# A change to a kernel

A Trainium2 kernel in raw Bass. Each change is traced through the code before it is run; then its result is given, and at the end why.

## The inputs

The reference program's inputs, by name, type and shape:

~~~text
L0_attn_hidden_states: float32 [4, 512, 512]
L0_attn_Wq: float32 [512, 2048]
L0_attn_Wk: float32 [512, 2048]
L0_attn_Wv: float32 [512, 2048]
L0_attn_Wo: float32 [2048, 512]
L0_attn_bo: float32 [512]
L0_ffn_gate_w: float32 [8, 512]
L0_ffn_gate_proj_w: float32 [8, 256, 512]
L0_ffn_up_proj_w: float32 [8, 256, 512]
L0_ffn_down_proj_w: float32 [8, 512, 256]
L0_c: float32 [4, 512]
L0_wmod: float32 [512, 3072]
L1_attn_W_in: float32 [1024, 512]
L1_attn_W_out: float32 [512, 1024]
L1_attn_A_theta: float32 [2, 512, 16]
L1_attn_B_real: float32 [2, 512, 16]
L1_attn_B_imag: float32 [2, 512, 16]
L1_attn_C_real: float32 [2, 512, 16]
L1_attn_C_imag: float32 [2, 512, 16]
L1_attn_norm_w: float32 [512]
L1_ffn_w_gate: float32 [512, 2048]
L1_ffn_w_up: float32 [512, 2048]
L1_ffn_w_down: float32 [2048, 512]
L1_c: float32 [4, 512]
L1_wmod: float32 [512, 3072]
~~~

## The kernel

This version passes the check below. Parts that the changes do not touch are left out, as marked.

~~~python
from contextlib import ExitStack
import concourse.bass as bass
from concourse import mybir
F32 = mybir.dt.float32
F32R = mybir.dt.float32r
BF16 = mybir.dt.bfloat16
I32 = mybir.dt.int32
U32 = mybir.dt.uint32
ALU = mybir.AluOpType
ACT = mybir.ActivationFunctionType
AX_X = mybir.AxisListType.X
P = 128
NB = 4
S = 512
H = 512
NT = S // P
NC = H // P
GA = 8
GE = 8
GD = 4
HD = 64
VW = 2 * HD + 2
DS = 16
# ... lines 24 to 26 left out
HI, LO = 0, 1
# ... lines 28 to 34 stand in the diff
def layernorms(stage, g, b):
# ... lines 36 to 43 stand in the diff
def ln_index(k, b):
# ... lines 45 to 50 stand in the diff
    return {1: 2, 3: 3}.get(b) if stage == "C" else None
def tail_of(stage, g, b):
    if b > 0:
        return (stage, g, b - 1) if stage != "C" else None
    if isinstance(g, int) and g == 0:
# ... lines 56 to 62 stand in the diff
                tail, ln = tail_of(stage, g, b), layernorms(stage, g, b)
                parts = [("tail", *tail)] if tail else []
                if ln:
# ... lines 66 to 74 stand in the diff
                    n += 1
# ... lines 76 to 81 stand in the diff
    if isinstance(g, int):
        return RING[("tail", stage, g, b)]
    return g * (NB * NT) + (RING[("tail", stage, 1, b)] - NB * NT)
def ring_before(stage, g, b):
    tail = tail_of(stage, g, b)
# ... lines 87 to 108 left out
def build(nc, x_in, wa, wbe, wdn, winout, coef, cT, wmod0, wmod1, gwT, bo, norm_w, out, rows_d):
    with ExitStack() as ctx:
        def sb(name, shape, dt=F32):
            return ctx.enter_context(nc.sbuf_tensor(name, shape, dt))
        def sem(name):
            return ctx.enter_context(nc.semaphore(name))
        x = sb("x", [P, NB * NT, H])
        hT = sb("hT", [P, 2, NC, NB * S], F32R)
        stage = sb("stage", [P, 2, 1024])
        tmp = sb("tmp", [P, 2, S])
        row = sb("row", [P, 2, H])
        xn = sb("xn", [P, NT, H])
        ident = sb("ident", [P, P])
        modc = sb("modc", [P, 4, 2, NC, NB])
        scT = sb("scT", [P, 2, NC, NB])
        cTs = sb("cTs", [P, 2, NC, NB])
# ... lines 125 to 142 left out
        def shared(makers):
            outs = []
            for maker in makers:
                with ExitStack() as part:
                    outs.append(maker(lambda name, shape, dt=F32: part.enter_context(
                        nc.sbuf_tensor(name, shape, dt))))
            return outs
# ... lines 150 to 161 stand in the diff
                    a("bor", [P, H]))
        def over_b(a):
            return (a("sg", [P, 2, S]), a("pr", [P, 2, S]), a("ab", [P, 2, 2, S], F32R),
                    a("Wd", [P, 2, 2, 512], F32R), a("crow", [P, 3, H]), a("sqj", [P, S], BF16),
# ... lines 166 to 172 stand in the diff
        wq = W1b[:, 0:2048].rearrange("p (s c n) -> p s c n", s=2, c=NC)
        wo = W1b[:, 2048:4096].rearrange("p (s c n) -> p s c n", s=2, c=2)
        gu = W2[:, :].rearrange("p (i s u c n) -> p i s u c n", i=2, s=2, u=2, c=NC)
        M = W1b[:, :].rearrange("p (s c n) -> p s c n", s=2, c=NC)
        gud = [w[:, :].rearrange("p (r s u c n) -> p r s u c n", r=2, s=2, u=2, c=NC) for w in (W1a, W1b)]
        wdd = W2[:, :].rearrange("p (s r n) -> p s r n", s=2, r=4)
        yn = [ct[:, 0, :], ct[:, 1, :], sg[:, 0, :], sg[:, 1, :]]
        def xn_of(k, b):
# ... lines 181 to 204 stand in the diff
        aconst = sem("stage_a_constants")
        pchain = sem("prologue_chain")
        stage_full = [sem(f"stage_full{i}") for i in range(2)]
        split_hi = sem("split_hi")
        split_done = sem("split_done")
        row_full = [sem(f"row_full{i}") for i in range(2)]
        crow_full = [sem(f"crow_full{i}") for i in range(3)]
        ring_full = sem("ring_full")
        ring_read = sem("ring_read")
        ring_done = sem("ring_done")
# ... lines 215 to 261 left out
        block = ctx.enter_context(nc.Block())
# ... lines 263 to 277 stand in the diff
                sp.dma_start(stage[:, j % 2, 0:size], src).then_inc(stage_full[j % 2], 16)
            def wa_slice(g, j):
                raw(g * NSA + j, j, wa[bass.ds(g, 1), :, j, :].rearrange("a p n -> p (a n)"), 1024)
# ... lines 281 to 283 left out
                raw(n, j, wbe[bass.ds(e, 1), :, off:off + size].rearrange("a p n -> p (a n)"), size)
# ... lines 285 to 310 stand in the diff
                    wb_slice(0, 1)
            def m_load(n):
                if n >= 4:
                    sp.wait_ge(m_used, n - 3)
                else:
                    sp.wait_ge(pj_full, 6 * NB * GA)
                sp.dma_start(mstage[:, n % 4, :], winout[n % 8]).then_inc(m_loaded[n % 4], 16)
# ... lines 318 to 343 left out
            def store(b):
                sp.wait_ge(ring_done, RING[("tail", "D", GD - 1, b)] + NT)
                sp.dma_start(out[b].rearrange("(t p) n -> p t n", p=P),
                             x[:, b * NT:(b + 1) * NT, :]).then_inc(out_stored, 16)
# ... lines 348 to 354 stand in the diff
            def mm3(o, lhs, rhs, start, stop, **kw):
                pe.matmul(o, lhs(HI), rhs(HI), start=start, stop=False, **kw)
# ... lines 357 to 362 left out
            def ring_slot(n, par):
                if not (isinstance(n, int) and n < 2):
                    pe.wait_ge(ring_read, n - 1)
                return TAIL[par]
# ... lines 367 to 369 left out
            def ln_transposes(ln, half):
                if ln is None:
                    return
                k, b = ln
                if half == 0:
                    pe.wait_ge(xn_ready, ln_index(k, b) + 1)
                for i in range(2):
                    n, c = RING[("ln", k, b, half)] + i, 2 * half + i
                    o = ring_slot(n, n % 2)
                    for t in range(NT):
                        last = pe.transpose(o[:, t * P:(t + 1) * P], xn_of(k, b)[:, t, c * P:(c + 1) * P], ident[:, :])
                    last.then_inc(ring_full, 1)
            def need_h(k, b):
                pe.wait_ge(ring_done, ln_end(k, b))
            def router(b):
# ... lines 385 to 388 left out
                for t in range(NT):
                    for c in range(NC):
                        last = mm3(o[:, t * 8:(t + 1) * 8], hcol(c, b, t), lambda s, c=c: gw[:, s, c, :],
                                   c == 0, c == NC - 1)
                last.then_inc(ring_full, 1)
            def extras(stage_, g, b):
# ... lines 395 to 428 stand in the diff
                if b == 0:
                    pe.wait_ge(split_done, g * NSA + 4)
                for t in range(NT):
                    o = ring_slot(n0 + t, par_of("A", g, b, t))
                    for c in range(2):
                        last = mm3(o[:, :], lambda h, c=c: ot[:, h, c, t * P:(t + 1) * P],
                                   lambda h, c=c: wo[:, h, c, :], c == 0, c == 1)
                    last.then_inc(ring_full, 1)
            def tails(stage_, g, b):
                tail = tail_of(stage_, g, b)
# ... lines 439 to 441 left out
                {"A": tail_a, "B": tail_b, "D": tail_d}[tail[0]](tail[1], tail[2], n0)
# ... lines 443 to 448 stand in the diff
                        pe.wait_ge(aconst, 1)
                if b == 0:
                    pe.wait_ge(split_done, g * NSA + 2)
                def accumulate(t):
# ... lines 453 to 455 left out
                    for pair in range(2):
                        last = mm3(bank[4][:, pair * VW:(pair + 1) * VW],
# ... lines 458 to 460 left out
                    last.then_inc(kvmm, 1)
                for t in range(NT):
                    if not (first and b == 0 and t < 2):
                        pe.wait_ge(pj_lo, s * 6 + (t - 1))
                    for c in range(NC):
                        last = mm3(bank[t % 2][:, :], hcol(c, b, t), lambda h, c=c: wkv[:, h, c, :],
                                   c == 0, c == NC - 1)
# ... lines 468 to 473 stand in the diff
                    pe.wait_ge(pj_lo, s * 6 + (3 + pair))
                    for c in range(NC):
                        last = mm3(bank[pair][:, :], lambda h, c=c: wq[:, h, c, pair * P:(pair + 1) * P],
                                   hrow(c, b), c == 0, c == NC - 1)
# ... lines 478 to 487 stand in the diff
                    for pair in range(2):
                        mm3(bank[banks[pair]][:, :], lambda h: kvb[:, h, pair, kind, :],
                            lambda h: qt[:, h, pair, :], True, True).then_inc(nn_full, 1)
# ... lines 491 to 591 left out
        @block.scalar
# ... lines 593 to 601 stand in the diff
                    prev = {"B": ("A", GA - 1), "D": ("B", GE - 1)}[stage_]
                    act.wait_ge(ring_read, RING[("tail", *prev, b + 2)] + NT)
                elif b >= 2:
                    act.wait_ge(ring_read, ring_at(stage_, g, b - 2) + NT)
                elif isinstance(g, int):
                    act.wait_ge(ring_read, RING[("tail", stage_, g - 1, b + 2)] + NT)
                else:
                    act.wait_ge(ring_read, g * (NB * NT) + (RING[("tail", stage_, 1, b + 2)] - 2 * NB * NT + NT))
                act.dma_start(row[:, b % 2, :], rows_d[kind, b, :].partition_broadcast(P)) \
                    .then_inc(row_full[b % 2], 16)
# ... lines 612 to 614 left out
            def split_a(g, j):
                dst = (W1a[:, 0:1024], W1a[:, 1024:2048], W1b[:, 0:1024], W1b[:, 2048:3072])[j]
                wsplit(g * 32 + 16 * (j // 2 + 1), j, dst, 1024)
            def split_b(e, j):
                dst = (W2[:, 0:1024], W2[:, 2048:3072], Wd[:, HI, 0, :], Wd[:, HI, 1, :])[j]
                wsplit(e * 32 + (8 * BASE_B + 16 * (j // 2 + 1)), j, dst, (1024, 1024, 512, 512)[j])
            def split_d(g, j):
                w = (W1a, W1a, W1b, W1b)[j] if j < 4 else None
                dst = w[:, (j % 2) * 2048:(j % 2) * 2048 + 1024] if j < 4 else \
                    W2[:, (j - 4) * 1024:(j - 3) * 1024]
                wsplit(g * 48 + (8 * BASE_D + 16 * (j // 2 + 1)), j, dst, 1024)
            def ln_out(ln, half):
                if ln is None:
# ... lines 628 to 635 stand in the diff
                    n, c = n0 + i, 2 * half + i
                    act.wait_ge(ring_full, n + 1)
                    if n >= 2:
                        act.wait_ge(ring_done, n - 1)
                    act.activation(tmp[:, n % 2, :], TAIL[n % 2][:, :], ACT.Identity,
                                   scale=modc[:, k, 1, c, b:b + 1], bias=modc[:, k, 0, c, b:b + 1]) \
                        .then_inc(ring_read, 1)
                    act.wait_ge(ring_read, n + 1)
# ... lines 644 to 648 left out
            def extras(stage_, g, b):
                rt = routed(stage_, g, b)
                if rt is not None:
                    router(rt)
            def pro():
# ... lines 654 to 673 stand in the diff
            def gated_rows(stage_, g, b):
# ... lines 675 to 680 left out
            def out_hi(s, pair):
                act.wait_ge(o_num, s * 2 + (pair - 1))
                act.activation(ot[:, HI, pair, :], bank[6 + pair][:, :], ACT.Copy).then_inc(o_hi, 1)
            def step_a(g, b):
# ... lines 685 to 691 stand in the diff
                        act.wait_ge(kvmm, s * 4 + (t - 1))
# ... lines 693 to 696 left out
                if b == 3 and not last:
# ... lines 698 to 703 stand in the diff
                    out_hi(s, 0)
                    out_hi(s, 1)
                for pair in range(2):
                    act.wait_ge(pj_full, s * 6 + (5 + pair))
# ... lines 708 to 715 stand in the diff
                kv = bank[4][:, 0:2 * VW].rearrange("p (a n) -> p a n", a=2)
                for lo in (0, HD):
                    q = slice(lo, lo + HD)
# ... lines 719 to 731 stand in the diff
                load_row("B", e, b)
                if first and b == 0:
                    for pair in range(2):
                        out_hi(NB * GA, pair)
                    act.wait_ge(kvmm, NT * NB * GA)
# ... lines 737 to 835 left out
        def _(dve):
            def link(ins, sem_, count):
                ins.then_inc(sem_, 1)
                dve.wait_ge(sem_, count)
            chain = {"ln": 0, "p": 0, "rt": 0}
            def seq(ins, which):
                chain[which] += 1
                link(ins, {"ln": ln_chain, "p": pchain, "rt": rt_chain}[which], chain[which])
            def take(n, par, after_act=False):
                if after_act:
                    dve.wait_ge(ring_read, n)
                dve.wait_ge(ring_full, n + 1)
                if not (isinstance(n, int) and n < 2):
                    dve.wait_ge(ring_done, n - 1)
# ... lines 850 to 853 left out
                    seq(dve.tensor_tensor(na[:, :], ve[:, :], rstd[:, :], ALU.mult), "ln")
# ... lines 855 to 858 left out
            def ln_stats(k, b, tiles):
                if 0 in tiles:
                    if k == 0:
                        dve.wait_ge(x_in_s[b], 16)
                    elif k == 3:
                        dve.wait_ge(c_add, NT * (b + 1))
                        dve.wait_ge(pq_add, NT * (b + 1))
                    else:
                        prev = {1: ("A", GA - 1), 2: ("B", GE - 1)}[k]
                        dve.wait_ge(ring_done, RING[("tail", *prev, b)] + NT)
                for t in tiles:
                    last = dve.bn_stats(st6[:, t, :], x[:, b * NT + t, :])
                seq(last, "ln")
                for t in tiles:
                    last = dve.bn_aggr(mv[:, t, :], st6[:, t, :])
                seq(last, "ln")
            def ln_rstd():
                seq(dve.tensor_scalar(ve[:, :], mv[:, :, 1], EPS, None, ALU.add), "ln")
                inv_sqrt()
            def ln_apply(k, b):
                n = ln_index(k, b)
                if n > 0:
                    dve.wait_ge(ring_full, ln_end((n - 1) // NB, (n - 1) % NB))
                if (k, b) in ((2, 1), (3, 0)):
                    dve.wait_ge(pq_add, NT * (b if b else 2))
                for t in range(NT):
                    last = dve.tensor_scalar(xn_of(k, b)[:, t, :], x[:, b * NT + t, :], mv[:, t, 0:1], rstd[:, t:t + 1],
                                             ALU.subtract, ALU.mult)
                last.then_inc(xn_ready, 1)
# ... lines 888 to 927 left out
                    router(rt)
# ... lines 929 to 990 stand in the diff
                    if NT - 1 in tiles:
                        ln_rstd()
            def tail_evac(stage_, g, b, t):
                tail = tail_of(stage_, g, b) if stage_ != "end" else ("D", GD - 1, 3)
# ... lines 995 to 1026 left out
            def out_lo(s, pair):
                dve.wait_ge(o_hi, s * 2 + (pair - 1))
                dve.tensor_tensor(ot[:, LO, pair, :], bank[6 + pair][:, :],
# ... lines 1030 to 1035 stand in the diff
                    dve.scalar_tensor_tensor(out=kt[:, t % 2, LO, :], in0=bank[t % 2][:, 0:256], scalar=0.0,
                                             in1=kt[:, t % 2, HI, :].bitcast(F32), op0=ALU.max, op1=ALU.subtract)
                    dve.tensor_tensor(vt[:, t % 2, LO, :, 0:P],
                                      bank[t % 2][:, 256:512].rearrange("p (a n) -> p a n", a=2),
                                      vt[:, t % 2, HI, :, 0:P].bitcast(F32), ALU.subtract).then_inc(pj_lo, 1)
                    if tail_of("A", g, b):
                        if t == 0:
# ... lines 1043 to 1061 stand in the diff
                    q = slice(lo, lo + HD)
                    dve.tensor_tensor(kvb[q, LO, :, 0, q], kv[q, :, q], kvb[q, HI, :, 0, q].bitcast(F32),
                                      ALU.subtract)
# ... lines 1065 to 1071 stand in the diff
                    if tail_of("A", g, b):
                        dve.wait_ge(o_num, s * 2)
# ... lines 1074 to 1079 stand in the diff
                dve.wait_ge(split_done, n)
                dve.tensor_tensor(W2[:, i * 2048 + 1024:(i + 1) * 2048], stage[:, i, :],
                                  W2[:, i * 2048:i * 2048 + 1024].bitcast(F32), ALU.subtract) \
                    .then_inc(split_done, 1)
# ... lines 1084 to 1129 left out
                seq(dve.tensor_scalar(ve[:, :], ssum[:, :], 1.0 / H, EPS_RMS, ALU.mult, ALU.add), "ln")
# ... lines 1131 to 1199 left out
        def _(pool):
# ... lines 1201 to 1207 left out
            def split_a(g, j):
                w, at = ((W1a, 0), (W1a, 1024), (W1b, 0), (W1b, 2048))[j]
                off = (2048, 2048, 1024, 1024)[j]
                wsplit(g * NSA + j, j, w[:, at + off:at + off + 1024], w[:, at:at + 1024], 1024)
# ... lines 1212 to 1225 left out
            def ln_out(ln, half):
                if ln is None:
                    return
                k, b = ln
                for i in range(2):
                    n, c = RING[("ln", k, b, half)] + i, 2 * half + i
                    pool.wait_ge(h_hi, ln_index(k, b) * NC + c + 1)
                    hs = slice(b * S, (b + 1) * S)
                    lo_part(hT[:, LO, c, hs], tmp[:, n % 2, :], hT[:, HI, c, hs]).then_inc(ring_done, 1)
# ... lines 1235 to 1242 left out
            def extras(stage_, g, b):
                rt = routed(stage_, g, b)
                if rt is not None:
                    n = RING[("rt", rt)]
                    pool.wait_ge(ring_read, n + 1)
                    pool.tensor_copy(lg[:, :, :], tmp[:, n % 2, 0:NT * 8].rearrange("p (t e) -> p t e", t=NT)) \
                        .then_inc(ring_done, 1)
            def add_tail(tail, n0):
                ts, tg, tb = tail
                key = RING[("tail", ts, tg if isinstance(tg, int) else 1, tb)]
                for t in range(NT):
                    pool.wait_ge(ring_read, n0 + t + 1)
                    xt = x[:, tb * NT + t, :]
                    pool.tensor_tensor(xt, xt, tmp[:, (key + t) % 2, :], ALU.add).then_inc(ring_done, 1)
            def tails(stage_, g, b):
                tail = tail_of(stage_, g, b)
                if tail:
                    add_tail(tail, ring_before(stage_, g, b))
            def pro():
                pool.memset(ident[:, :], 0.0).then_inc(zeroed, 1)
# ... lines 1263 to 1296 stand in the diff
                tails("B", e, b)
# ... lines 1298 to 1363 left out
    coef = np.stack([a[f"L1_attn_{n}"].reshape(8, P, DS).transpose(1, 0, 2)
                     for n in ("A_theta", "B_real", "B_imag", "C_real", "C_imag")], axis=1)
    cT = np.stack([a[f"L{i}_c"].T.reshape(NC, P, NB).transpose(1, 0, 2) for i in range(2)], axis=1)
# ... lines 1367 to 1376 left out
    rows_d = nc.dram_tensor("rows_d", (6, NB, H), F32, kind="Internal").ap()
# ... lines 1378 to 1380 left out
~~~

## The check

Each version is built for the chip and then run in the instruction-level simulator with its race detector on. The run must end, and the outputs must be finite and agree with the reference within bounds. A version can fail by a data race, a semaphore race, a deadlock, NaN or inf, wrong values, a read of memory that it has not written, or a refusal by the build. The simulator fills memory that was never written with NaN and refuses most reads of bytes that still belong to an earlier tile. The race detector takes semaphore waits and drains, with what follows from them, as order. Queue order serves between TensorE's matmuls and transposes, except in the row-tile case below; on another engine it does not order a compute instruction's write after an earlier compute instruction's read, whatever the distance. It also counts as data races, when nothing orders them, two engines on one PSUM bank and 32-partition quadrant, reads included; two matmuls from different row tiles of one tiling mode into one bank and quadrant; and two Pool instructions in which different Q7 cores both read or both write the same 16 partitions, the cores being counted from each operand's start partition. A wait on an engine's compute instruction covers its earlier compute instructions. Most reads of SBUF or PSUM bytes last written under another tensor's name are refused, padding included.

## Change 1, to the kernel above

~~~diff
--- before.py
+++ after.py
@@ -28,7 +28,9 @@
 R_GA0, R_GB0, R_P1, R_Q1, R_R1, R_GB1 = range(6)
 SA, CA, GAT, SB, CB, GBT = range(6)
 COL_KIND = {SA: 0, CA: 1, SB: 2, CB: 3}
-ROW_PART = [(0, GAT), (0, GBT), (1, SA), (1, CA), (1, GAT), (1, GBT)]
+ROW_KIND = {(0, GAT): R_GA0, (0, GBT): R_GB0, (1, SA): R_Q1, (1, CA): R_P1, (1, GAT): R_R1, (1, GBT): R_GB1}
+MOD_PARTS = [(0, GAT), (0, SB), (0, CB), (0, GBT), (1, GAT), (1, SA), (1, CA), (1, SB), (1, CB), (1, GBT)]
+MOD_PLACE = [(0, 0), (0, 1), (0, 2), (1, 0), (1, 2), (2, 0), (2, 1), (2, 2), (3, 0), (3, 2)]
 NSA, NSB, NSD = 4, 4, 6
 BASE_B = NSA * GA
 BASE_D = BASE_B + NSB * GE
@@ -36,8 +38,10 @@
     nxt = {"A": 1, "B": 2}.get(stage)
     if stage == "C":
         return (2, b + 2) if b < 2 else (3, b - 2)
+    if stage == "A" and isinstance(g, int) and g == 0:
+        return (0, b + 1) if b < 3 else None
     if isinstance(g, int) and g == 0 and b < 2:
-        return {"A": 0, "B": 1, "D": 3}[stage], b + 2
+        return {"B": 1, "D": 3}[stage], b + 2
     if nxt and isinstance(g, int) and g == 7 and b >= 2:
         return nxt, b - 2
     return None
@@ -45,6 +49,14 @@
     return k * NB + b
 def routed(stage, g, b):
     return b if stage == "B" and isinstance(g, int) and g == 0 else None
+def mod_part(g, b, place):
+    if isinstance(g, int) and g == 0 and (b, place) in MOD_PLACE:
+        return MOD_PLACE.index((b, place))
+    return None
+def mod_uses(i):
+    if i is None:
+        return []
+    return (["row"] if MOD_PARTS[i] in ROW_KIND else []) + (["col"] if MOD_PARTS[i][1] in COL_KIND else [])
 def gated_in(stage, g, b):
     if stage == "B" and isinstance(g, int) and g == GE - 1 and b >= 2:
         return b - 2
@@ -56,7 +68,7 @@
         return {"A": None, "B": ("A", GA - 1, 3), "C": ("B", GE - 1, 3), "D": None}[stage]
     return stage, g - 1, 3
 def plan_ring():
-    at, n = {("ln", 0, 0, 0): 0, ("ln", 0, 0, 1): 2, ("ln", 0, 1, 0): 4, ("ln", 0, 1, 1): 6}, 8
+    at, n = {("ln", 0, 0, 0): 0, ("ln", 0, 0, 1): 2}, 4
     for stage, groups in (("A", GA), ("B", GE), ("C", 1), ("D", GD)):
         for g in range(groups):
             for b in range(NB):
@@ -66,9 +78,12 @@
                     halves = [("ln", *ln, 0), ("ln", *ln, 1)]
                     parts = {"A": halves[:1] + parts + halves[1:], "B": halves[:1] + parts + halves[1:],
                              "C": parts + halves, "D": halves + parts}[stage]
+                if stage == "A" and g == 0:
+                    mods = [[("mod", i, use) for use in mod_uses(i)] for i in (mod_part(0, b, k) for k in range(3))]
+                    parts = mods[0] + mods[1] + (halves if ln else []) + mods[2] + ([("tail", *tail)] if tail else [])
                 for part in parts:
                     at[part] = n
-                    n += NT if part[0] == "tail" else NC // 2
+                    n += {"tail": NT, "ln": NC // 2, "mod": 1}[part[0]]
                 rt = routed(stage, g, b)
                 if rt is not None:
                     at[("rt", rt)] = n
@@ -76,6 +91,8 @@
     at[("tail", "D", GD - 1, 3)] = n
     return at
 RING = plan_ring()
+def mod_end(i):
+    return RING[("mod", i, mod_uses(i)[-1])] + 1
 def ln_end(k, b):
     return RING[("ln", k, b, 1)] + NC // 2
 def ring_at(stage, g, b):
@@ -150,12 +167,12 @@
         (W1a, mstage) = shared([lambda a: a("W1a", [P, 4096], F32R), lambda a: a("mstage", [P, 4, 1024])])
         hold1 = sb("hold1", [P, 4096])
         W1b = sb("W1b", [P, 4096], F32R)
-        (W2, xw, (prow, ptmp)) = shared([lambda a: a("W2", [P, 4096], F32R),
+        (W2, xw, (mw, prow)) = shared([lambda a: a("W2", [P, 4096], F32R),
                                      lambda a: a("xw", [P, 2, NT, H]),
-                                     lambda a: (a("prow", [NB, 6, H]), a("ptmp", [NB, 2, H]))])
+                                     lambda a: (a("mw", [P, NC * H]), a("prow", [NB, 4, H]))])
         hold2 = sb("hold2", [P, 4096])
         def over_pro(a):
-            return a("wm", [P, 4, NC * H]), a("cin", [P, 5, 8, DS])
+            return a("before_wm", [P, 2064]), a("wm", [P, 2, NC * H])
         def over_a(a):
             return (a("kt", [P, 2, 2, 256], F32R), a("vt", [P, 2, 2, 2, VW], F32R), a("qt", [P, 2, 2, S], F32R),
                     a("ot", [P, 2, 2, S], F32R), a("kvb", [P, 2, 2, 2, P], F32R), a("rr", [P, 2, S]),
@@ -166,7 +183,7 @@
                     a("ct", [P, 2, S]))
         def over_d(a):
             return (a("hh", [P, 4, S]), a("mx", [P, S]), a("fl", [P, 6, S], BF16), a("ad", [P, 4, 2, S], F32R))
-        ((wm, cin), (kt, vt, qt, ot, kvb, rr, bor), (sg, pr, ab, Wd, crow, sqj, ct),
+        ((_, wm), (kt, vt, qt, ot, kvb, rr, bor), (sg, pr, ab, Wd, crow, sqj, ct),
          (hh, mx, fl, ad)) = shared([over_pro, over_a, over_b, over_d])
         hold3 = sb("hold3", [P, 9000])
         wkv = W1a[:, :].rearrange("p (s c n) -> p s c n", s=2, c=NC)
@@ -181,24 +198,26 @@
             if k == 2 and b >= 2:
                 return xw[:, b - 2, :, :]
             return xn
+        cin = xn[:, 0:2, :].rearrange("p t n -> p (t n)")[:, 0:5 * 8 * DS] \
+            .rearrange("p (k i s) -> p k i s", k=5, i=8)
         ab4 = xn
         bank = [ctx.enter_context(nc.psum_tensor(f"bank{i}", [P, 512], F32)) for i in range(8)]
         TAIL = bank[2:4]
         YB = [0, 1, 4, 5, 6, 7]
         x_in_s = [sem(f"x_loaded{b}") for b in range(NB)]
-        small_loaded = sem("small_loaded")
+        c_loaded = sem("c_loaded")
+        coef_loaded = sem("coef_loaded")
         bo_loaded = sem("bo_loaded")
-        wm_loaded = [sem(f"wmod_loaded{i}") for i in range(4)]
+        wm_loaded = [sem(f"wmod_loaded{i}") for i in range(2)]
+        mw_loaded = sem("wmod_part_loaded")
         nw_loaded = sem("norm_w_loaded")
         gw_loaded = sem("router_weights_loaded")
         zeroed = sem("identity_zeroed")
         silu_c = sem("silu_c_done")
         col_full = sem("mod_columns_full")
         col_done = sem("mod_columns_done")
-        rowp_full = sem("mod_row_full")
-        rowp_done = sem("mod_row_done")
-        rows_ready = sem("rows_ready")
-        rows_stored = sem("rows_stored")
+        mod_chain = sem("mod_row_chain")
+        row_stored = [sem(f"mod_row_stored{i}") for i in range(6)]
         const_ready = sem("constants_ready")
         gw_hi_s = sem("router_weights_hi")
         gw_ready = sem("router_weights_ready")
@@ -263,15 +282,12 @@
         NSP = 17
         @block.sync
         def _(sp):
-            sp.dma_start(cTs[:, :, :, :], cT).then_inc(small_loaded, 16)
-            sp.dma_start(cin[:, :, :, :], coef).then_inc(small_loaded, 16)
-            def wmod_part(n):
-                src = (wmod0, wmod1)[n // 6][n % 6]
-                if n >= 4:
-                    sp.wait_ge(col_full, sum(m % 6 in COL_KIND for m in range(n - 3)))
-                    if any((m // 6, m % 6) in ROW_PART for m in range(n - 3)):
-                        sp.wait_ge(rowp_full, sum((m // 6, m % 6) in ROW_PART for m in range(n - 3)))
-                sp.dma_start(wm[:, n % 4, :], src).then_inc(wm_loaded[n % 4], 16)
+            sp.dma_start(cTs[:, :, :, :], cT).then_inc(c_loaded, 16)
+            def mod_load(i):
+                if i > 0:
+                    sp.wait_ge(ring_full, mod_end(i - 1))
+                layer, part = MOD_PARTS[i]
+                sp.dma_start(mw[:, :], (wmod0, wmod1)[layer][part]).then_inc(mw_loaded, 16)
             def raw(n, j, src, size):
                 if not (isinstance(n, int) and n < 2):
                     sp.wait_ge(split_done, n - 1)
@@ -285,26 +301,28 @@
             def wd_slice(g, j):
                 raw(g * NSD + (BASE_D + j), j, wdn[bass.ds(g, 1), :, j, :].rearrange("a p n -> p (a n)"), 1024)
             def pro():
-                wmod_part(0)
-                wmod_part(1)
+                for part in (SA, CA):
+                    sp.dma_start(wm[:, part, :], wmod0[part]).then_inc(wm_loaded[part], 16)
                 wa_slice(0, 0)
                 wa_slice(0, 1)
-                wmod_part(2)
-                wmod_part(3)
+                mod_load(0)
                 wa_slice(0, 2)
                 wa_slice(0, 3)
-                for n in range(4, 12):
-                    wmod_part(n)
-                sp.wait_ge(rows_ready, 1)
-                sp.dma_start(rows_d.rearrange("k b n -> b k n"), prow[:, :, :]).then_inc(rows_stored, 16)
+                sp.dma_start(bor[:, :], bo.partition_broadcast(P)).then_inc(bo_loaded, 16)
             def step_a(g, b):
-                if isinstance(g, int) and g == 0 and b == 0:
-                    sp.wait_ge(aconst, 1)
-                    sp.dma_start(bor[:, :], bo.partition_broadcast(P)).then_inc(bo_loaded, 16)
+                first = isinstance(g, int) and g == 0
                 if b == 2 and not (isinstance(g, int) and g == GA - 1):
-                    for j in range(3):
-                        wa_slice(g + 1, j)
-                if b == 0 and not (isinstance(g, int) and g == 0):
+                    wa_slice(g + 1, 0)
+                    wa_slice(g + 1, 1)
+                if first:
+                    for i in ((1, 2, 3), (4, 5), (6, 7, 8), (9,))[b]:
+                        mod_load(i)
+                    if b == 3:
+                        sp.wait_ge(ring_full, ln_end(0, 3))
+                        sp.dma_start(cin, coef).then_inc(coef_loaded, 16)
+                if (b == 3 if first else b == 2) and not (isinstance(g, int) and g == GA - 1):
+                    wa_slice(g + 1, 2)
+                if b == 0 and not first:
                     wa_slice(g, 3)
                 if b == 2 and isinstance(g, int) and g == GA - 1:
                     wb_slice(0, 0)
@@ -348,7 +366,8 @@
             def epi():
                 store(3)
                 sp.wait_ge(out_stored, 16 * NB)
-                sp.wait_ge(rows_stored, 16)
+                for stored in row_stored:
+                    sp.wait_ge(stored, 16)
             walk(sp, pro, step_a, step_b, step_c, step_d, epi)
         @block.tensor
         def _(pe):
@@ -395,34 +414,34 @@
                 rt = routed(stage_, g, b)
                 if rt is not None:
                     router(rt)
+            def mod_columns(o, w, layer):
+                w = w.rearrange("p (c n) -> p c n", c=NC)
+                for m in range(NC):
+                    for c in range(NC):
+                        last = pe.matmul(o[:, m * NB:(m + 1) * NB], w[:, c, m * P:(m + 1) * P],
+                                         scT[:, layer, c, :], start=c == 0, stop=c == NC - 1)
+                return last
+            def mod_products(g, b, place):
+                i = mod_part(g, b, place)
+                for use in mod_uses(i):
+                    n, layer = RING[("mod", i, use)], MOD_PARTS[i][0]
+                    pe.wait_ge(mw_loaded, 16 * (i + 1))
+                    o = ring_slot(n, n % 2)
+                    if use == "col":
+                        last = mod_columns(o[:, 0:16], mw[:, :], layer)
+                    else:
+                        for c in range(NC):
+                            last = pe.matmul(o[0:NB, :], scT[:, layer, c, :], mw[:, c * H:(c + 1) * H],
+                                             start=c == 0, stop=c == NC - 1)
+                    last.then_inc(ring_full, 1)
             def pro():
                 pe.wait_ge(silu_c, 1)
-                cols, rows = COL_KIND, ROW_PART
-                for n in range(12):
-                    layer, kind = n // 6, n % 6
-                    w = wm[:, n % 4, :].rearrange("p (c n) -> p c n", c=NC)
-                    pe.wait_ge(wm_loaded[n % 4], 16 * (n // 4 + 1))
-                    if kind in cols:
-                        k, sc = 2 * layer + cols[kind] // 2, cols[kind] % 2
-                        o = bank[0 if k == 0 else 1]
-                        for m in range(NC):
-                            at = ((k % 4) * 2 + sc) * 16 + m * NB
-                            for c in range(NC):
-                                last = pe.matmul(o[:, at:at + NB], w[:, c, m * P:(m + 1) * P],
-                                                 scT[:, layer, c, :], start=c == 0, stop=c == NC - 1)
-                        last.then_inc(col_full, 1)
-                    if (layer, kind) in rows:
-                        i = rows.index((layer, kind))
-                        if i >= 2:
-                            pe.wait_ge(rowp_done, i - 1)
-                        for c in range(NC):
-                            last = pe.matmul(bank[6 + i % 2][0:NB, :], scT[:, layer, c, :], w[:, c, :],
-                                             start=c == 0, stop=c == NC - 1)
-                        last.then_inc(rowp_full, 1)
+                for part in (SA, CA):
+                    pe.wait_ge(wm_loaded[part], 16)
+                    mod_columns(bank[part][:, 0:16], wm[:, part, :], 0).then_inc(col_full, 1)
                 pe.wait_ge(const_ready, 1)
-                for b in range(2):
-                    ln_transposes((0, b), 0)
-                    ln_transposes((0, b), 1)
+                ln_transposes((0, 0), 0)
+                ln_transposes((0, 0), 1)
             def tail_a(g, b, n0):
                 s = g * NB + b
                 pe.wait_ge(o_lo, s * 2 + 2)
@@ -443,6 +462,7 @@
             def step_a(g, b):
                 s = g * NB + b
                 first = isinstance(g, int) and g == 0
+                ln = layernorms("A", g, b)
                 if first:
                     need_h(0, b)
                     if b == 0:
@@ -468,6 +488,8 @@
                     last.then_inc(pj_full, 1)
                     if t > 0:
                         accumulate(t - 1)
+                    if t in (0, 2):
+                        mod_products(g, b, t // 2)
                 if b == 0:
                     pe.wait_ge(split_done, g * NSA + 3)
                 for pair in range(2):
@@ -478,10 +500,14 @@
                     last.then_inc(pj_full, 1)
                     if pair == 0:
                         accumulate(NT - 1)
-                ln = layernorms("A", g, b)
-                ln_transposes(ln, 0)
+                    if first:
+                        ln_transposes(ln, pair)
+                if not first:
+                    ln_transposes(ln, 0)
+                mod_products(g, b, 2)
                 tails("A", g, b)
-                ln_transposes(ln, 1)
+                if not first:
+                    ln_transposes(ln, 1)
                 pe.wait_ge(pj_lo, s * 6 + 6)
                 pe.wait_ge(kvb_lo, s + 1)
                 for kind, banks in ((1, (5, 4)), (0, (6, 7))):
@@ -593,9 +619,9 @@
         def _(act):
             def load_row(stage_, g, b):
                 kind = {"A": R_GA0, "B": R_GB0, "D": R_GB1}[stage_]
+                if isinstance(g, int) and g == 0 and b == 0:
+                    act.wait_ge(row_stored[kind], 16)
                 if stage_ == "A" and isinstance(g, int) and g == 0:
-                    if b == 0:
-                        act.wait_ge(rows_stored, 16)
                     if b >= 2:
                         act.wait_ge(ring_read, RING[("tail", "A", 0, b - 2)] + NT)
                 elif isinstance(g, int) and g == 0 and b < 2:
@@ -628,8 +654,10 @@
                     return
                 k, b = ln
                 n0 = RING[("ln", k, b, half)]
-                if k < 2:
-                    act.wait_ge(col_done, (2, 8)[k])
+                if k == 0:
+                    act.wait_ge(col_done, 2)
+                elif k == 1:
+                    act.wait_ge(ring_done, mod_end(9))
                 if n0 > 0:
                     act.wait_ge(ring_read, n0)
                 for i in range(2):
@@ -654,20 +682,18 @@
                 for b in range(NB):
                     act.dma_start(x[:, b * NT:(b + 1) * NT, :], x_in[b].rearrange("(t p) n -> p t n", p=P)) \
                         .then_inc(x_in_s[b], 16)
-                act.wait_ge(small_loaded, 32)
+                act.wait_ge(c_loaded, 16)
                 act.activation(scT[:, :, :, :], cTs[:, :, :, :], ACT.Silu).then_inc(silu_c, 1)
-                for j in range(2):
-                    split_a(0, j)
                 ln_out((0, 0), 0)
                 ln_out((0, 0), 1)
-                split_a(0, 2)
-                split_a(0, 3)
-                ln_out((0, 1), 0)
-                ln_out((0, 1), 1)
+                for j in range(NSA):
+                    split_a(0, j)
             def crows(which, b):
-                if b > 0 and which < 2:
+                if b == 0:
+                    act.wait_ge(row_stored[R_P1 + which], 16)
+                elif which < 2:
                     act.wait_ge(pq_sum, NT * b)
-                elif b > 0:
+                else:
                     act.wait_ge(y_read, NT * b)
                 act.dma_start(crow[:, which, :], rows_d[R_P1 + which, b, :].partition_broadcast(P)) \
                     .then_inc(crow_full[which], 16)
@@ -685,7 +711,9 @@
                 s = g * NB + b
                 first = isinstance(g, int) and g == 0
                 last = isinstance(g, int) and g == GA - 1
-                load_row("A", g, b)
+                ln = layernorms("A", g, b)
+                if not (first and b == 0):
+                    load_row("A", g, b)
                 for t in range(NT):
                     act.wait_ge(pj_full, s * 6 + (t + 1))
                     if not (first and b == 0 and t < 2):
@@ -698,6 +726,8 @@
                     split_a(g + 1, 0)
                     split_a(g + 1, 1)
                 if b == 3 and last:
+                    for stored in row_stored:
+                        act.wait_ge(stored, 16)
                     split_b(0, 0)
                     split_b(0, 1)
                 if tail_of("A", g, b):
@@ -708,8 +738,10 @@
                     if pair == 0 and not (first and b == 0):
                         act.wait_ge(nn_full, s * 4)
                     act.activation(qt[:, HI, pair, :], bank[pair][:, :], ACT.Relu).then_inc(pj_hi, 1)
-                ln = layernorms("A", g, b)
-                ln_out(ln, 0)
+                    if first:
+                        ln_out(ln, pair)
+                if not first:
+                    ln_out(ln, 0)
                 act.wait_ge(kvmm, s * 4 + 4)
                 if first and b == 0:
                     act.wait_ge(aconst, 1)
@@ -719,13 +751,15 @@
                     act.activation(kvb[q, HI, :, 0, q], kv[q, :, q], ACT.Copy)
                     ins = act.activation(kvb[q, HI, :, 1, q], kv[q, :, P:P + 1].to_broadcast([HD, 2, HD]), ACT.Copy)
                 ins.then_inc(kvb_hi, 1)
-                ln_out(ln, 1)
+                if not first:
+                    ln_out(ln, 1)
                 if b == 3 and not last:
                     split_a(g + 1, 2)
                 if b == 0 and not first:
                     act.wait_ge(ring_full, ring_before("A", g, b) + NT)
                     split_a(g, 3)
-                extras("A", g, b)
+                if first and b == 0:
+                    load_row("A", g, b)
             def step_b(e, b):
                 s = e * NB + b
                 first = isinstance(e, int) and e == 0
@@ -929,62 +963,39 @@
             def pro():
                 for e in range(8):
                     dve.memset(iota8[:, e:e + 1], float(e))
-                dve.wait_ge(small_loaded, 32)
+                dve.memset(kvb[:, :, :, :, :].bitcast(F32), 0.0)
+                dve.memset(vt[:, :, HI, :, P:VW].bitcast(F32), 1.0)
+                dve.memset(vt[:, :, LO, :, P:VW].bitcast(F32), 0.0).then_inc(aconst, 1)
+                ln_stats(0, 0, range(NT))
+                ln_rstd()
+                ln_apply(0, 0)
+                for part in (SA, CA):
+                    dve.wait_ge(col_full, part + 1)
+                    dve.tensor_scalar(modc[:, 0, part, :, :],
+                                      bank[part][:, 0:16].rearrange("p (c b) -> p c b", c=NC),
+                                      float(part), None, ALU.add).then_inc(col_done, 1)
+                for j in range(2):
+                    dve.wait_ge(split_hi, j + 1)
+                    if j > 0:
+                        dve.wait_ge(split_done, j)
+                    dve.tensor_tensor(W1a[:, 2048 + j * 1024:3072 + j * 1024], stage[:, j, :],
+                                      W1a[:, j * 1024:(j + 1) * 1024].bitcast(F32), ALU.subtract) \
+                        .then_inc(split_done, 1)
+            def tuple_coefficients():
+                dve.wait_ge(coef_loaded, 16)
                 for j, other in ((1, 3), (2, 4)):
                     seq(dve.scalar_tensor_tensor(out=cin[:, j, :, :], in0=cin[:, 0, :, :], scalar=0.0,
                                                  in1=cin[:, j, :, :], op0=ALU.mult, op1=ALU.add), "p")
                     seq(dve.tensor_tensor(cin[:, j, :, :], cin[:, j, :, :], cin[:, other, :, :], ALU.mult), "p")
                 seq(dve.tensor_tensor(cin[:, 1, :, :], cin[:, 1, :, :], cin[:, 2, :, :], ALU.subtract), "p")
                 seq(dve.tensor_reduce(kcoef[:, :], cin[:, 1, :, :], AX_X, ALU.add), "p")
-                ln_stats(0, 0, range(NT))
-                ln_rstd()
-                ln_apply(0, 0)
-                def columns(n, k, sc):
-                    dve.wait_ge(col_full, n)
-                    src = bank[0 if k == 0 else 1][:, (k * 2 + sc) * 16:(k * 2 + sc + 1) * 16] \
-                        .rearrange("p (c b) -> p c b", c=NC)
-                    dve.tensor_scalar(modc[:, k, sc, :, :], src, float(sc), None, ALU.add).then_inc(col_done, 1)
-                columns(2, 0, 0)
-                columns(2, 0, 1)
-                def fetch(i, dst):
-                    dve.wait_ge(rowp_full, i + 1)
-                    ins = dve.tensor_copy(dst, bank[6 + i % 2][0:NB, :])
-                    link(ins, rowp_done, i + 1)
-                def gate(v, dst, done=None):
-                    seq(dve.tensor_scalar(ptmp[:, 1, :], v, 0.0, 2.0, ALU.is_ge, ALU.mult), "p")
-                    seq(dve.scalar_tensor_tensor(out=v, in0=v, scalar=-1.0, in1=v, op0=ALU.mult, op1=ALU.max), "p")
-                    seq(dve.tensor_scalar(v, v, 0.25, None, ALU.max), "p")
-                    ins = dve.scalar_tensor_tensor(out=dst, in0=ptmp[:, 1, :], scalar=-1.0, in1=v,
-                                                   op0=ALU.add, op1=ALU.mult)
-                    if done:
-                        ins.then_inc(done, 1)
-                    else:
-                        seq(ins, "p")
-                fetch(0, ptmp[:, 0, :])
-                gate(ptmp[:, 0, :], prow[:, R_GA0, :])
-                fetch(1, ptmp[:, 0, :])
-                gate(ptmp[:, 0, :], prow[:, R_GB0, :])
-                fetch(2, prow[:, R_Q1, :])
-                fetch(3, prow[:, R_P1, :])
-                fetch(4, ptmp[:, 0, :])
-                gate(ptmp[:, 0, :], prow[:, R_GB1, :])
-                g1 = prow[:, R_GB1, :]
-                seq(dve.scalar_tensor_tensor(out=prow[:, R_P1, :], in0=prow[:, R_P1, :], scalar=1.0, in1=g1,
-                                             op0=ALU.add, op1=ALU.mult), "p")
-                seq(dve.tensor_tensor(prow[:, R_Q1, :], prow[:, R_Q1, :], g1, ALU.mult), "p")
-                dve.wait_ge(nw_loaded, 16)
-                seq(dve.tensor_tensor(prow[:, R_R1, :], prow[:, R_R1, :], g1, ALU.mult), "p")
-                fetch(5, ptmp[:, 0, :])
-                gate(ptmp[:, 0, :], prow[:, R_GB1, :], rows_ready)
-                for n, (k, sc) in enumerate(((1, 0), (1, 1), (2, 0), (2, 1), (3, 0), (3, 1))):
-                    columns(8, k, sc)
-                dve.wait_ge(col_full, 8)
-                dve.memset(kvb[:, :, :, :, :].bitcast(F32), 0.0)
-                dve.memset(vt[:, :, HI, :, P:VW].bitcast(F32), 1.0)
-                dve.memset(vt[:, :, LO, :, P:VW].bitcast(F32), 0.0).then_inc(aconst, 1)
-                ln_stats(0, 1, range(NT))
-                ln_rstd()
-                ln_apply(0, 1)
+            def mod_evac(g, b, place):
+                i = mod_part(g, b, place)
+                for use in mod_uses(i):
+                    n = RING[("mod", i, use)]
+                    take(n, n % 2, True)
+                    rows, cols = (slice(0, NB), slice(0, S)) if use == "row" else (slice(0, P), slice(0, 16))
+                    dve.tensor_copy(tmp[rows, n % 2, cols], TAIL[n % 2][rows, cols]).then_inc(ring_read, 1)
             def stats(ln, tiles):
                 if ln:
                     ln_stats(*ln, tiles)
@@ -1030,6 +1041,7 @@
                                   ot[:, HI, pair, :].bitcast(F32), ALU.subtract).then_inc(o_lo, 1)
             def step_a(g, b):
                 s = g * NB + b
+                first = isinstance(g, int) and g == 0
                 ln = layernorms("A", g, b)
                 for t in range(NT):
                     dve.wait_ge(pj_hi, s * 6 + (t + 1))
@@ -1043,19 +1055,26 @@
                             invert(s, 1)
                         if t >= 2:
                             normalise(s, t % 2)
-                    if t in (1, 2):
+                    if first and t < 2:
+                        stats(ln, (2 * t, 2 * t + 1))
+                    elif first and t == 2 and ln:
+                        ln_apply(*ln)
+                    elif not first and t in (1, 2):
                         stats(ln, (2 * t - 2, 2 * t - 1))
+                    if t in (1, 3):
+                        mod_evac(g, b, t // 2)
                 if tail_of("A", g, b):
                     out_lo(s, 0)
                     out_lo(s, 1)
-                if ln:
+                if ln and not first:
                     ln_apply(*ln)
                 for pair in range(2):
                     dve.wait_ge(pj_hi, s * 6 + (5 + pair))
                     dve.scalar_tensor_tensor(out=qt[:, LO, pair, :], in0=bank[pair][:, :], scalar=0.0,
                                              in1=qt[:, HI, pair, :].bitcast(F32), op0=ALU.max,
                                              op1=ALU.subtract).then_inc(pj_lo, 1)
-                tail_evac("A", g, b, 0)
+                if not first:
+                    tail_evac("A", g, b, 0)
                 dve.wait_ge(kvb_hi, s + 1)
                 kv = bank[4][:, 0:2 * VW].rearrange("p (a n) -> p a n", a=2)
                 for lo in (0, HD):
@@ -1065,7 +1084,8 @@
                     last = dve.tensor_tensor(kvb[q, LO, :, 1, q], kv[q, :, P:P + 1].to_broadcast([HD, 2, HD]),
                                              kvb[q, HI, :, 1, q].bitcast(F32), ALU.subtract)
                 last.then_inc(kvb_lo, 1)
-                for t in range(1, NT):
+                mod_evac(g, b, 2)
+                for t in range(0 if first else 1, NT):
                     tail_evac("A", g, b, t)
                 for pair in range(2):
                     dve.wait_ge(nn_full, s * 4 + (pair + 1))
@@ -1074,6 +1094,8 @@
                     dve.tensor_scalar(rr[:, pair, :], bank[(5, 4)[pair]][:, :], 1e-6, None, ALU.max) \
                         .then_inc(r_max, 1)
                 invert(s + 1, 0)
+                if first and b == 3:
+                    tuple_coefficients()
             def split_b(e, i):
                 n = e * NSB + (BASE_B + i)
                 dve.wait_ge(split_hi, n + 1)
@@ -1263,34 +1285,97 @@
                 pool.wait_ge(zeroed, 1)
                 pool.affine_select(out=ident[:, :], in_=ident[:, :], compare_op=ALU.not_equal, fill=1.0, base=0,
                                    pattern=[[-1, P]], channel_multiplier=1).then_inc(const_ready, 1)
-                pool.dma_start(prow[:, R_R1, :], norm_w.partition_broadcast(NB)).then_inc(nw_loaded, 16)
                 pool.dma_start(gwr[:, :, :], gwT).then_inc(gw_loaded, 16)
                 pool.wait_ge(gw_loaded, 16)
                 pool.tensor_copy(gw[:, HI, :, :], gwr[:, :, :]).then_inc(gw_hi_s, 1)
                 pool.wait_ge(gw_hi_s, 1)
                 lo_part(gw[:, LO, :, :], gwr[:, :, :], gw[:, HI, :, :]).then_inc(gw_ready, 1)
-                split_a(0, 0)
-                split_a(0, 1)
                 ln_out((0, 0), 0)
                 ln_out((0, 0), 1)
                 split_a(0, 2)
                 split_a(0, 3)
-                ln_out((0, 1), 0)
-                ln_out((0, 1), 1)
+            def chained(ins):
+                chain[0] += 1
+                ins.then_inc(mod_chain, 1)
+                pool.wait_ge(mod_chain, chain[0])
+            chain = [0]
+            SIGN, ROW_A, GATE1, ROW_B = range(4)
+            def gate(n, v, dst):
+                sign, res = prow[:, SIGN, :], prow[:, dst, :]
+                chained(pool.tensor_scalar(sign, v, 0.0, None, ALU.is_ge))
+                chained(pool.tensor_scalar(res, v, 0.25, None, ALU.max))
+                chained(pool.tensor_tensor(res, res, sign, ALU.mult))
+                chained(pool.tensor_scalar(v, v, -0.25, None, ALU.min))
+                chained(pool.tensor_scalar(sign, sign, -1.0, 1.0, ALU.mult, ALU.add))
+                chained(pool.tensor_tensor(v, v, sign, ALU.mult))
+                pool.tensor_tensor(res, res, v, ALU.add).then_inc(ring_done, 1)
+                pool.wait_ge(ring_done, n + 1)
+            def store_row(kind, src):
+                pool.dma_start(rows_d[kind], prow[:, src, :]).then_inc(row_stored[kind], 16)
+            def mod_out(g, b, place):
+                i = mod_part(g, b, place)
+                for use in mod_uses(i):
+                    n = RING[("mod", i, use)]
+                    layer, part = MOD_PARTS[i]
+                    pool.wait_ge(ring_read, n + 1)
+                    if use == "col":
+                        k, sc = 2 * layer + COL_KIND[part] // 2, COL_KIND[part] % 2
+                        pool.tensor_scalar(modc[:, k, sc, :, :],
+                                           tmp[:, n % 2, 0:16].rearrange("p (c b) -> p c b", c=NC),
+                                           float(sc), None, ALU.add).then_inc(ring_done, 1)
+                        continue
+                    v, kind = tmp[0:NB, n % 2, :], ROW_KIND[(layer, part)]
+                    if kind == R_GA0:
+                        gate(n, v, ROW_A)
+                        store_row(kind, ROW_A)
+                    elif kind == R_GB0:
+                        gate(n, v, ROW_B)
+                        store_row(kind, ROW_B)
+                    elif kind == R_R1:
+                        gate(n, v, GATE1)
+                        pool.dma_start(prow[:, SIGN, :], norm_w.partition_broadcast(NB)).then_inc(nw_loaded, 16)
+                        pool.wait_ge(nw_loaded, 16)
+                        chained(pool.tensor_tensor(prow[:, SIGN, :], prow[:, SIGN, :], prow[:, GATE1, :], ALU.mult))
+                        store_row(kind, SIGN)
+                    elif kind == R_Q1:
+                        pool.wait_ge(row_stored[R_GA0], 16)
+                        pool.tensor_tensor(prow[:, ROW_A, :], v, prow[:, GATE1, :], ALU.mult) \
+                            .then_inc(ring_done, 1)
+                        pool.wait_ge(ring_done, n + 1)
+                        store_row(kind, ROW_A)
+                    elif kind == R_P1:
+                        pool.wait_ge(row_stored[R_GB0], 16)
+                        pool.tensor_scalar(prow[:, ROW_B, :], v, 1.0, None, ALU.add).then_inc(ring_done, 1)
+                        pool.wait_ge(ring_done, n + 1)
+                        chained(pool.tensor_tensor(prow[:, ROW_B, :], prow[:, ROW_B, :], prow[:, GATE1, :], ALU.mult))
+                        store_row(kind, ROW_B)
+                    else:
+                        pool.wait_ge(row_stored[R_R1], 16)
+                        pool.wait_ge(row_stored[R_Q1], 16)
+                        gate(n, v, ROW_A)
+                        store_row(kind, ROW_A)
             def step_a(g, b):
+                first = isinstance(g, int) and g == 0
+                mod_out(g, b, 0)
+                mod_out(g, b, 1)
                 if b == 3 and not (isinstance(g, int) and g == GA - 1):
-                    for j in range(3):
+                    for j in range(2 if first else 3):
                         split_a(g + 1, j)
                 if b == 3 and isinstance(g, int) and g == GA - 1:
                     split_b(0, 0)
                     split_b(0, 1)
                 ln = layernorms("A", g, b)
                 ln_out(ln, 0)
+                if first:
+                    ln_out(ln, 1)
+                mod_out(g, b, 2)
                 tails("A", g, b)
-                if b == 0 and not (isinstance(g, int) and g == 0):
+                if first and b == 3:
+                    split_a(1, 2)
+                if b == 0 and not first:
                     split_a(g, 3)
-                ln_out(ln, 1)
-                extras("A", g, b)
+                if not first:
+                    ln_out(ln, 1)
             def step_b(e, b):
                 ln = layernorms("B", e, b)
                 ln_out(ln, 0)
~~~

### Trace

1. Hunks in order.
- Tables: `ROW_KIND`, `MOD_PARTS`, `MOD_PLACE`, `mod_part`, `mod_uses`, `mod_end`. `layernorms("A", 0, b)` becomes `(0, b+1)`, and `plan_ring` gains `mod` entries.
- Memory: `mw` and `prow` lie over `W2`; `wm` shrinks to two parts behind `before_wm`; `cin` becomes a view of `xn`.
- Semaphores: `row_stored[6]`, `mw_loaded`, `mod_chain`, `coef_loaded` and `c_loaded` replace the row and small-load ones.
- SP: `mod_load`, the `coef` load and an early `bor` load.
- PE: `mod_columns` and `mod_products`, through `TAIL`.
- ACT: `load_row`, `ln_out`, `crows` and `split_a` order.
- DVE: the first two weight low parts, `mod_evac`, `tuple_coefficients`.
- Pool: `gate`, `mod_out`, row stores.

2. Ring numbers for group 0. ln(0,0) is 0-3.
- b=0: mod0 4, mod1 5, ln(0,1) 6-9, mod2 10.
- b=1: mod3 11, ln(0,2) 12-15, mod4 16, tail 17-20.
- b=2: mod5 row 21 and col 22, mod6 23 and 24, ln(0,3) 25-28, mod7 29, tail 30-33.
- b=3: mod8 34, mod9 35, tail 36-39.

Group 1 then has tails at 40, 44, 48, 52, with its own b=3 at 56.
PE issues place 0 after t=0, place 1 after t=2, an LN half after each pair, place 2, then tails: the same order.
DVE evacuates at t=1, at t=3, after `kvb_lo`, then tails from 0. ACT runs both halves. Pool runs mod 0, mod 1, both halves, mod 2, tails. All agree.

3. Does the closed form still hold for a symbolic group? `ring_at(0, 3)` would be 56-16 = 40, equal to the table. `load_row`'s last branch at g=1, b=0 gives 16+52-32+4 = 40, which is tail (0,2)+4; at b=1 it gives 44, which is tail (0,3)+4. `add_tail`'s parity key 56 is even, as 40 is. The numbers agree.

4. Overlap of `wm` with `kvb` and `vt`, which DVE now memsets at the start (`kvb` to 0.0, the last columns of `vt` to 1.0 in HI and 0.0 in LO). `wm` takes 4096 words, qt and ot exactly. kvb starts at 6160 and bor at 8208, so neither the memsets nor the early bor load meets `wm`. qt is first written after `act.wait_ge(pj_full, s * 6 + (5 + pair))`, a later PE instruction than the reads of `wm`; that wait covers them.

5. `mw` (2048 words) and `prow` (4·512 words) fill 4096, the size of `W2`. Who guards the first `W2` write? ACT, before `split_b(0, 0)`, runs `for stored in row_stored: act.wait_ge(stored, 16)`. The last store depends on mod9, hence on PE's last read of `mw` through ring_full, ring_read and Pool. Low parts follow `split_hi`. The reuse is ordered.

6. `mw` has a single buffer. `mod_load(i)` waits `ring_full >= mod_end(i-1)`: 5 for i=1, 6 for i=2, 23 for i=6, 35 for i=9. PE waits `mw_loaded >= 16*(i+1)`. Only one load is ever in flight, so sixteens cannot mix. SP's order at b=2 is wa(1,0), wa(1,1), needing split_done 3 and 4, which the prologue's splits supply. At b=3, wa(1,2) needs split_done 5, supplied by Pool's split(1,0) after mod8 and before mod9. mod9's own load precedes it on SP, so no cycle forms.

7. `TAIL` and `tmp` reuse. PE at n waits ring_read n-1; DVE at n waits ring_read n, ring_full n+1 and ring_done n-1. In `gate`, Pool rewrites `v` in `tmp`; every such write is chained before `ring_done`, and slot n+2 is refilled only after ring_done n+1. For n=21 and 22, both evacuated at t=1, PE's col product waits ring_read 21, which DVE's row evacuation gives. n=23 waits ring_done 22, which needs Pool's Q1 row and `row_stored[R_GA0]`, a store issued at b=0. It moves.

8. First-group LN cycle. ACT's half 0 of ln(0,1) waits ring_read 6, given by DVE at t=3, and ring_full 7, given by PE after pair 0. PE's n=8 needs ring_read 7, from ACT's n=6. DVE's `ln_apply` at t=2 waits ring_full 4 for (0,1) and 10 for (0,2), both from the previous step. DVE then needs `kvb_hi`, which ACT gives after PE's `accumulate(3)`, issued before half 0. The moved `tail_evac(0)` follows `kvb_lo`, while PE waits on `kvb_lo` only after issuing tails. Suspicion of a circle answered.

9. Prologue banks. `mod_columns` writes banks 0 and 1; DVE reads them on col_full 1 and 2. PE's first kv product overwrites bank 0 with no pj_lo wait. `need_h(0, b)` waits ring_done 4, which follows ACT's `col_done` 2 and therefore both DVE reads. Each new `start` clears bits only over finished groups; the Trainium skill's PSUM page says data stays.

10. `split_a(0, 0..1)` on DVE: ranges 2048:3072 and 3072:4096 match Pool's `at + off`. j=1 waits split_done 1. ACT's matching high parts come after `ln_out`, which needs only DVE work placed before the split. Pool's `wsplit` wait for n=2 is left out, so whether it waits split_done 2 cannot be read.

11. `prow` hazards. ROW_A is reused by Q1 after `row_stored[R_GA0]` and by GB1 after `row_stored[R_Q1]`; ROW_B after `row_stored[R_GB0]`; SIGN, sent for R1, is reused only after `row_stored[R_R1]`. GATE1 is made at mod4 and read at mod5 and mod6. All operands start at partition 0, so Q7 cores agree. The arithmetic: v>=0 gives max(v, .25), v<0 gives min(v, -.25), the same as the removed sign times clamped magnitude. R1, Q1 and P1 products match the removed formulas.

12. `modc`: k=1 sc 0 and 1 from mods 1, 2; k=2 from 5, 6; k=3 from 7, 8. ACT's first reader of k=1 waits `ring_done` 36, after all of them. Column layout m*NB+b is read as (c b).

13. `cin` in `xn`: 640 of 1024 words, same tensor name. SP waits ring_full 29, the last transpose of ln(0,3). DVE waits `coef_loaded`, and every step is chained, so the next `ln_apply` into `xn` at g=7 comes after the reads.

14. `load_row("A", 0, 0)` at ACT's end of b=0 waits `row_stored[R_GA0]`; Pool reaches that store with only DVE's t=1 evacuation. Its user is the tail in b=1. `crows` and B, D loads wait their own kinds before first use.

15. Weighing: no printed line leaves an access unordered. Riskiest is DVE joining the `split_done` chain, whose Pool half is unseen; next is `W2` over `mw` and `prow`, closed by ACT's waits on all `row_stored`. The forecast is that the version passes.

Verdict before the run: it passes the check (chance of passing: 80 in 100).

### Result

The version passed the check.

## Why change 1 passed

A near version failed with a data race:

~~~text
PsumBankConflict: PSUM bank conflict (core 0): DVE READ(bank0) and the earlier PE WRITE(bank0) both use PSUM bank 0, partitions 0-31, and nothing orders them: the earlier instruction is PE instruction #25 and engine DVE is only synchronized with PE instructions through #16.
Prior Instruction I-362 :  PE Matmult out=[dt.float32@bank0_set+24:[[512, 128], [1, 4]]] in=[dt.float32@scT_set:[[32, 128], [1, 4]], dt.float32@wm_set+2304:[[4096, 128], [1, 128]]] start_tensor_calc=True stop_tensor_calc=False tile_size=(128, 128) tile_position=(0, 0) 
[cut]
~~~

From that version to this one:

~~~diff
--- before.py
+++ after.py
@@ -439,5 +439,5 @@
                 for part in (SA, CA):
                     pe.wait_ge(wm_loaded[part], 16)
-                    mod_columns(bank[0][:, part * 16:part * 16 + 16], wm[:, part, :], 0).then_inc(col_full, 1)
+                    mod_columns(bank[part][:, 0:16], wm[:, part, :], 0).then_inc(col_full, 1)
                 pe.wait_ge(const_ready, 1)
                 ln_transposes((0, 0), 0)
@@ -973,5 +973,5 @@
                     dve.wait_ge(col_full, part + 1)
                     dve.tensor_scalar(modc[:, 0, part, :, :],
-                                      bank[0][:, part * 16:part * 16 + 16].rearrange("p (c b) -> p c b", c=NC),
+                                      bank[part][:, 0:16].rearrange("p (c b) -> p c b", c=NC),
                                       float(part), None, ALU.add).then_inc(col_done, 1)
                 for j in range(2):
~~~

The easiest place to break is the prologue's modulation columns. PE runs `for part in (SA, CA)`, and each part's last matmul increments `col_full`. DVE waits `col_full, part + 1`, so its read of part 0 may start while PE is still issuing part 1; nothing in the loop makes PE wait for that read. This version is safe because the accesses fall in different banks: `mod_columns(bank[part][:, 0:16], ...)` on PE and `bank[part][:, 0:16]` on DVE.

The near version used `bank[0][:, part * 16:part * 16 + 16]` in both places, with disjoint columns but one bank. Its message fits: DVE is synchronized through PE #16, the sixteen matmuls of part 0. PE #25 is the ninth of part 1 (m=2, c=0), at `bank0_set+24` with weights at `wm_set+2304`, that is 2048 + 256. It meets a DVE read of bank 0.

The deciding rule comes from the message and the Trainium skill's PSUM page: two engines must not use one bank and quadrant unordered, whichever columns they touch. Later reuse of banks 0 and 1 is ordered by `act.wait_ge(col_done, 2)` followed by `need_h(0, b)`. By the skill page the near version could collide on a chip too, where the two accesses overlap in time (not run).

The trace in hindsight. The forecast was right. Step 9 came nearest: it names banks 0 and 1 and orders both DVE reads before the kv products, but never asks what PE writes while DVE reads part 0, so the separating line was not given as the reason.

Step 7 is false in "waits ring_read 21, which DVE's row evacuation gives". Entries 0 to 20 already give 21, the last being the final tail entry of b=1. Evacuating row 21 gives 22, which PE needs for entry 23. The conclusion that it moves still holds.

The ring numbers of step 2 and the word offsets of step 4 recount correctly. Step 10 left Pool's `wsplit` wait open because its line is left out; the pass settles that doubt for the simulator only. Step 15 ranked that doubt first and did not list the bank risk at all.

To carry over. When a change lets one engine read a finished PSUM result while PE goes on to the next group, check that the next group's matmuls go to another bank or wait for that read; disjoint columns of one bank and quadrant do not suffice.
